# Two-layer transformer block: cross-attention over a context, routed feed-forward layers

A Trainium2 kernel in raw Bass, and a series of changes to it. Each change is traced through the code, then its result is given.

The kernel runs five engine programs that are ordered only by semaphores; a `Signal` maps each key to the count that its semaphore has reached when that key's work is done. In the first phase the sync queue loads weights and context through three `raw` slots, the scalar engine writes the high half of each split and the vector engine or GpSimd writes the low half. The tensor engine multiplies the halves in 64 steps of `kv_products`, whose results are scaled or rotated and stored to scratch memory in HBM. Quantised input tiles, transposes and the first feed-forward layer are placed between those steps by tables such as `A_TURN_AT` and `FFN_TURN_AT`. A second phase runs 64 attention heads with prefetched weights, and a third the last feed-forward layer, reusing the same SBUF bytes.

## The inputs

The reference program's inputs, by name, type and shape:

~~~text
x: float32 [2, 512, 1024]
ctx_4096: float32 [2, 1024, 1024]
mask_BxSxS2_ff0: float32 [2, 512, 1024]
L0_xattn_x1_scale: float32 [1]
L0_xattn_x1_zp: float32 [1]
L0_xattn_x2_scale: float32 [1]
L0_xattn_x2_zp: float32 [1]
L0_ffn_W: float32 [1024, 1024]
L0_ffn_b: float32 [1024]
L0_ffn_A: float32 [8, 16, 1024]
L0_ffn_B: float32 [8, 1024, 16]
L0_ffn_router_W: float32 [8, 1024]
L0_ffn_router_b: float32 [8]
L1_xattn_wq: float32 [1024, 4096]
L1_xattn_wk: float32 [1024, 1024]
L1_xattn_wv: float32 [1024, 1024]
L1_xattn_wo: float32 [4096, 1024]
L1_ffn_W_up: float32 [1024, 1024]
L1_ffn_gate_w: float32 [4, 1024]
L1_ffn_expert_bias: float32 [4]
L1_ffn_lora_A: float32 [4, 8, 1024]
L1_ffn_lora_B: float32 [4, 1024, 8]
~~~

## The kernel

This version passes the check below. Parts that the changes do not touch are left out, as marked.

~~~python
from contextlib import ExitStack
import concourse.bass as bass
from concourse import mybir
F32 = mybir.dt.float32
F32R = mybir.dt.float32r
BF16 = mybir.dt.bfloat16
F16 = mybir.dt.float16
I32 = mybir.dt.int32
ALU = mybir.AluOpType
ACT = mybir.ActivationFunctionType
AX = mybir.AxisListType.X
MAGIC = 12582912.0
EPS = 1e-5
LOWEST = -3.4028234663852886e38
class Signal:
    def __init__(self, nc, ctx, name, order, step=1):
        self.sem = ctx.enter_context(nc.semaphore(name))
        self.step = step
        self.value = {key: (n + 1) * step for n, key in enumerate(order)}
        self.last = len(order) * step
    def __getitem__(self, key):
        return self.value[key]
def fl(ap):
    return ap.rearrange("p a b -> p (a b)")
def f32(ap):
    return ap.bitcast(F32)
def mm3(e, dst, lh, ll, rh, rl, start, stop):
    e.matmul(dst, ll, rh, start=start, stop=False)
    e.matmul(dst, lh, rl, start=False, stop=False)
    return e.matmul(dst, lh, rh, start=False, stop=stop)
def build(nc, A, out):
    with ExitStack() as ctx:
        build_in(nc, ctx, A, out)
RAW = (
    "w0:0 c0:1 c1:2 w1:0 c2:1 c3:2 c4:0 c5:1 c6:2 c7:0 w2:1 x0:2 w3:0 w4:1 x1:2 w5:0 x2:2 w6:1 x3:2 w7:0 x4:2 w8:1 "
    "x5:2 w9:0 x6:2 w10:1 x7:2 w11:0 w12:1 x8:2 w13:0 w14:1 x9:2 w15:0 w16:1 c8:2 w17:0 c9:1 c10:2 c11:1 c12:2 c13:0 "
    "c14:1 c15:2 w18:0 w19:1 x10:2 w20:0 w21:1 x11:2 w22:0 x12:2 w23:1 x13:2 w24:0 x14:2 w25:1 x15:2 w26:0 w27:1 "
    "w28:0 w29:1 w30:0 c16:2 w31:1 w32:0 c18:2 c17:1 c19:0 w33:1 c20:2 c21:0 c22:1 c23:2"
)
RAW_SLOT = {key: int(slot) for key, slot in (one.split(":") for one in RAW.split())}
RAW_ORDER = list(RAW_SLOT)
RAW_BEFORE = {}
for _slot in range(3):
    _in = [key for key in RAW_ORDER if RAW_SLOT[key] == _slot]
    RAW_BEFORE.update(zip(_in[1:], _in))
SPLIT_ORDER = (
    ["w0", "c0", "c1", "w1", "c2", "c3", "c4", "c5", "c6", "c7"] + [f"w{n}" for n in range(2, 17)]
    + ["c8", "c9", "c10", "w17", "c11", "c12", "c13", "c14", "c15"] + [f"w{n}" for n in range(18, 32)]
    + ["c16", "w32", "c17", "c18", "c19", "w33", "c20", "c21", "c22", "c23"]
)
LO_ON_POOL = [f"w{n}" for n in range(4, 32, 2) if n != 18]
LO_ON_DVE = [key for key in SPLIT_ORDER if key not in LO_ON_POOL]
KS = [s for s in range(64) if s // 2 % 2 == 1]
VS = [s for s in range(64) if s // 2 % 2 == 0]
KV_BANKS = [0, 1, 2, 3, 6]
VALUES_AT = {p: {1: 2}.get(p, 0) for p in list(range(1, 63)) + [64]}
LNS = [(stage, i) for stage in "xfhy" for i in range(8)]
LN_AT = {key: n for n, key in enumerate(LNS)}
TEMP = {("x", i): (0, 1, 2, 0)[i % 4] for i in range(8)}
TEMP.update({("f", i): (0, 1, 2, 0, 2, 0, 4, 3)[i] for i in range(8)})
TEMP.update({("h", i): (1, 2, 4, 3, 1, 2, 0, 1)[i] for i in range(8)})
TEMP.update({("r", 0): 1, ("r", 1): 0})
L0_TEMP = [1, 2, 1, 2, 1, 2, 1, 2]
L0_BANKS = [7, 4, 5]
FFN_BANKS = [[0, 1], [2, 6], [3, 4]] + [[0, 1], [2, 3]] * 2 + [[0, 1]]
W_ORDER = [("q", n) for n in range(8)]
for _p in range(1, 65):
    if _p < 61:
        W_ORDER += [("q", 2 * _p + 6), ("o", _p + 1, 0), ("o", _p + 1, 1), ("q", 2 * _p + 7)]
    else:
        W_ORDER += [("o", _p + 1, 0), ("o", _p + 1, 1)]
W_AT = {key: n for n, key in enumerate(W_ORDER)}
W_SLOT = [n % 4 if n < 250 else 2 + n % 2 for n in range(len(W_ORDER))]
W_BEFORE = {n: max([m for m in range(n) if W_SLOT[m] == W_SLOT[n]], default=None) for n in range(len(W_ORDER))}
UP_AT = {(62, 2): 0, (62, 3): 1, (63, 0): 2, (63, 1): 3, (63, 2): 4, (64, 0): 5, (64, 1): 6, (64, 2): 7}
UP_SLOT = [0, 1, 2, 0, 1, 0, 1, 0]
UP_BEFORE = {3: 0, 4: 1, 5: 3, 6: 4, 7: 5}
UP_ON_DVE = [2, 3]
UP_LOAD_AT = {(62, 0): 0, (62, 1): 1, (62, 2): 2, (62, 3): 3, (63, 0): 4, (63, 3): 5, (64, 0): 6, (64, 1): 7}
def build_in(nc, ctx, A, out):
    def alloc(stack, name, shape, dt=F32):
        return stack.enter_context(nc.sbuf_tensor(name, shape, dt))
    def signal(name, order, step=1):
        return Signal(nc, ctx, name, list(order), step)
    ps = ctx.enter_context(nc.psum_tensor("ps", [128, 8, 512], F32))
    k_d = nc.dram_tensor("k_scratch", [16, 128, 2, 1024], F32, kind="Internal").ap()
    v_d = nc.dram_tensor("v_scratch", [16, 128, 2, 1024], F16, kind="Internal").ap()
    h_d = nc.dram_tensor("h_scratch", [2, 128, 4, 2, 2, 512], F32, kind="Internal").ap()
    x2_d = nc.dram_tensor("x2_scratch", [8, 128, 1024], F32, kind="Internal").ap()
    x3_d = nc.dram_tensor("x3_scratch", [8, 128, 1024], F32, kind="Internal").ap()
    def bank(b):
        return ps[:, b, :]
    def pair(b):
        return fl(ps[:, b:b + 2, :])
# ... lines 95 to 130 left out
    xa = x_lo
    wqh = alloc(two, "wqh", [128, 3, 512], F32R)
    wql = alloc(two, "wql", [128, 3, 512], F32R)
    araw = alloc(two, "araw", [128, 4, 512])
    hTb = alloc(two, "hTb", [128, 4, 2, 2, 128], F32R)
    woh = alloc(two, "woh", [128, 2, 2, 512], F32R)
    ksb = alloc(two, "ksb", [128, 2, 2, 1024], F32R)
    mask = alloc(two, "mask", [128, 4, 1024])
    cosq = alloc(two, "cosq", [128, 512])
    sinq = alloc(two, "sinq", [128, 512])
    psb = alloc(two, "psb", [128, 3, 1024])
    qsb = alloc(two, "qsb", [128, 2, 2, 512], F32R)
    pp = alloc(two, "pp", [128, 3, 2048], F16)
    osb = alloc(two, "osb", [128, 3, 2, 512], F32R)
    hTc = alloc(two, "hTc", [128, 4, 2, 2, 128], F32R)
    pT = alloc(two, "pT", [128, 2, 16, 512], F16)
    st = alloc(two, "st", [128, 4, 20])
    alloc(two, "pad4", [128, 432])
    hTa = alloc(two, "hTa", [128, 4, 2, 4, 128], F32R)
    vsb = alloc(two, "vsb", [128, 16, 128], F16)
    wol = alloc(two, "wol", [128, 2, 2, 512], F32R)
    ua = alloc(two, "ua", [128, 512])
    ta = alloc(two, "ta", [128, 512])
    two.close()
    at_cosq = ExitStack()
    alloc(at_cosq, "pad_cosq", [128, 68 * 256])
    raw3c = alloc(at_cosq, "raw3c", [128, 1024])
    at_cosq.close()
    at_ua = ExitStack()
    alloc(at_ua, "pad_ua", [128, 186 * 256])
    raw3b = alloc(at_ua, "raw3b", [128, 1024])
    at_ua.close()
    three = ExitStack()
    upb = alloc(three, "upb", [128, 1, 2, 1024], F32R)
    ag_raw = alloc(three, "ag_raw", [128, 288])
    ag = alloc(three, "ag", [128, 8, 2, 36], F32R)
    alloc(three, "pad0", [128, 160])
    raw3a = alloc(three, "raw3a", [128, 1024])
    alloc(three, "pad2", [128, 1024])
    upc = alloc(three, "upc", [128, 1, 2, 1024], F32R)
    alloc(three, "pad3", [128, 2048])
    upd = alloc(three, "upd", [128, 1, 2, 1024], F32R)
    h4 = alloc(three, "h4", [128, 2, 1024])
    x3 = alloc(three, "x3", [128, 3, 1024])
    lbr = alloc(three, "lbr", [128, 1024])
    h4h = alloc(three, "h4h", [128, 2, 8, 128], F32R)
    h4l = alloc(three, "h4l", [128, 2, 8, 128], F32R)
    alloc(three, "pad1", [128, 8192])
    upf = alloc(three, "upf", [128, 1, 2, 1024], F32R)
    lbh = alloc(three, "lbh", [128, 1024], F32R)
    lbl = alloc(three, "lbl", [128, 1024], F32R)
# ... lines 182 to 191 left out
    def turned(H):
        return pT[:, 1 - H % 2, :, :]
    def h2(k, hl):
        return h2s[:, :, hl, k, :]
    def x_tile(i):
        return x_lo[:, i, :] if i < 4 else x_hi[:, i - 4, :]
    def slot(c, hl):
        s = c % 9
        if s == 6:
            return spare[:, hl, :]
        return slots[:, s if s < 6 else s - 1, hl, :]
    def vhl(o, hl):
        return vhl_sb[:, o, hl, :]
    def temp(key):
        t = TEMP[key]
        return tmp[:, t, :] if t < 3 else (cosk if t == 3 else sink)[:, :]
# ... lines 208 to 221 left out
    def hT(k, hl):
        return (hTa if k < 4 else hTb if k < 6 else hTc)[:, :, hl, k % 4 if k < 6 else k - 6, :]
    def hT_part(w):
        return hTa[:, :, :, 2 * w:2 * w + 2, :] if w < 2 else (hTb if w == 2 else hTc)[:, :, :, :, :]
    def w_dst(key, hl):
        if key[0] == "q":
            return (wql if hl else wqh)[:, key[1] % 3, :]
        return (wol if hl else woh)[:, key[1] % 2, key[2], :]
# ... lines 230 to 234 left out
    def up(k, hl):
        t, j = [(upa, 0), (upa, 1), (upb, 0), (upc, 0), (upf, 0), (upd, 0), (upe, 0), (upe, 1)][k]
        return t[:, j, hl, :]
    def gate_bank(i):
        return 5 if i < 2 else 7
    def raw3(k):
        return (raw3a, raw3b, raw3c)[UP_SLOT[k]][:, :]
    def has_wo(q):
        return 2 <= q < 66
    def steps():
        for s in range(64):
            if s % 32 == 0:
                yield [0 + s, 1 + s, 2 + s, 3 + s]
            elif s % 32 > 3:
                yield [s]
    def group_order(group):
        if len(group) == 1:
            return [(k, s) for k in range(8) for s in group]
        first, second = group[:2], group[2:]
        out = [(0, s) for s in first]
        for k in range(1, 8):
            out += [(k, s) for s in first] + [(k - 1, s) for s in second]
        return out + [(7, s) for s in second]
    def halves_done(s):
        return [s - 2, s - 1] if s % 4 == 2 else []
    X_NORM_AT = {0: 0, 8: 1, 12: 2, 16: 3, 25: 4, 36: 5, 40: 6, 44: 7}
    X_QUANTISE_AT = {6: 0, 10: 1, 14: 2, 18: 3, 26: 4, 38: 5, 42: 6, 46: 7}
    A_TURN_AT = {9: 0, 14: 1, 18: 2, 22: 3, 29: 4, 41: 5, 45: 6, 50: 7}
    C_LOAD_AT = {4: 1, 6: 2, 8: 3, 10: 4, 12: 5, 14: 6, 16: 7, 20: 8, 24: 9, 38: 11, 40: 12, 42: 13, 44: 14, 46: 15}
    C_QUANTISE_AT = {0: 0, 5: 1, 7: 2, 9: 3, 11: 4, 13: 5, 15: 6, 17: 7, 25: 8, 27: 9, 37: 10, 39: 11, 41: 12, 43: 13,
                     45: 14, 47: 15}
    L0_AT = {24: 0, 53: 1}
    FFN_NORM_AT = {49: 0, 55: 1, 57: 2, 59: 3}
    FFN_TURN_AT = {56: 0, 59: 1}
    BIAS_AT = {56: 0, 57: 1, 60: 2, 61: 3}
    quantised = []
    for n in range(64):
        if n in C_QUANTISE_AT:
            quantised.append(("x", C_QUANTISE_AT[n]))
        if n in X_QUANTISE_AT:
            quantised.append(("a", X_QUANTISE_AT[n]))
    h_tiles = [("h", i) for i in range(8)]
    heads = range(64)
    t_kv = signal("t_kv", [k for s in range(64) for k in ([(s, j) for j in range(7)] if s % 32 == 31 else []) + [s]])
    t_atr = signal("t_atr", range(8))
    t_l0 = signal("t_l0", [k for b in range(2) for k in [(b, "c", 0), (b, "c", 1)] + [(b, n) for n in range(8)]])
    t_htr = signal("t_htr", [("f", i) for i in range(8)] + h_tiles)
    t_rt = signal("t_rt", range(2))
    t_lt = signal("t_lt", range(2))
    t_fm = signal("t_fm", [(i, nh) for i in range(8) for nh in range(2)])
    t_fl = signal("t_fl", [(i, nh) for i in range(8) for nh in range(2)])
    t_q = signal("t_q", [(H, w) for H in range(64) for w in range(4)])
    t_s = signal("t_s", range(256))
    t_av = signal("t_av", heads)
    t_wo = signal("t_wo", [(q, i) for q in range(2, 66) for i in range(4)])
    t_h4 = signal("t_h4", range(8))
    t_g = signal("t_g", range(8))
    t_z = signal("t_z", range(8))
    t_l3 = signal("t_l3", [(i, nh) for i in range(8) for nh in range(2)])
# ... lines 294 to 375 left out
    def lo_done(e, key):
        if key[0] == "x":
            e.wait_ge(v_bq.sem, v_bq[key])
        elif key in LO_ON_DVE:
            e.wait_ge(v_lo.sem, v_lo[key])
        else:
# ... lines 382 to 387 left out
    def weights_split(e):
        e.wait_ge(p_lo.sem, p_lo.last)
        e.wait_ge(v_lo.sem, v_lo.last)
    def sync_program(e):
        def load_raw(key):
            if key in RAW_BEFORE:
                lo_done(e, RAW_BEFORE[key])
            r = RAW_SLOT[key]
            e.dma_start(raw[:, r, :], raw_src(key)).then_inc(d_raw[r].sem, 16)
        def load(name, dst):
            e.dma_start(dst, A[name]).then_inc(d_const[name].sem, 16)
        def store(s):
            o = s % 2
            dst = (k_d if s in KS else v_d)[s // 32 * 8 + s % 32 // 4, :, :, o * 512:o * 512 + 512]
            if s in KS:
                e.wait_ge(p_klo.sem, p_klo[s])
                e.dma_start(dst, f32(khl[:, o, :, :])).then_inc(d_khl[o].sem, 16)
            else:
                e.wait_ge(v_klo.sem, v_klo[s])
                e.dma_start(dst, vhl_sb[:, o, :, :]).then_inc(d_vhl[o].sem, 16)
        for key in ("w0", "c0", "c1", "w1", "c2", "c3", "c4", "c5", "c6", "c7"):
            load_raw(key)
        load("cosk", cosk[:, :])
        load("sink", sink[:, :])
        load("scal", scal[:, 0:4])
        load_raw("w2")
        load_raw("x0")
        load_raw("w3")
        for i in range(4):
            e.dma_start(x_tile(i), A["x"][i]).then_inc(d_x[i].sem, 16)
        load("identf", identf[:, :])
        load("identb", identb[:, :])
        load("onesb", onesb[:, :])
        for group in steps():
            s = group[0]
            n = s // 2
            if len(group) > 1:
                if s == 32:
                    for key in ("c12", "c13", "c14"):
                        load_raw(key)
                    store(31)
                    for key in ("c15", "w18", "w19", "x10"):
                        load_raw(key)
                for r in group[:3]:
                    store(r)
                if s == 0:
                    for i in range(4, 8):
                        e.dma_start(x_tile(i), A["x"][i]).then_inc(d_x[i].sem, 16)
                continue
            if s % 2 == 0 and s < 60 and n not in (14, 15):
                load_raw(f"w{n + 2}")
            if s == 28:
                load_raw("w16")
                load_raw("c8")
            if s == 30:
                load_raw("w17")
                load_raw("c9")
            if s == 57:
                load_raw("c16")
            if s == 60:
                load_raw("w32")
                load_raw("c18")
            if s == 62:
                load_raw("c17")
            if s == 55:
                e.wait_ge(v_l0.sem, v_l0[1, 7, 1])
                e.dma_start(ctab[:, :], A["bias"]).then_inc(d_const["bias"].sem, 16)
                load("rw", small[:, 64:128])
                load("rb", small[:, 40:56])
            for r in halves_done(s):
                store(r)
            if s == 31:
                load_raw("c10")
                load_raw("c11")
            if s == 63:
                load_raw("c19")
            if s - 1 in KS:
                store(s - 1)
            if s in C_LOAD_AT:
                load_raw(f"x{C_LOAD_AT[s]}")
        load_raw("w33")
        load_raw("c20")
        store(63)
        for c in range(21, 24):
            load_raw(f"c{c}")
        def store_x2(i):
            e.wait_ge(v_x2.sem, v_x2[i, 1])
            e.dma_start(x2_d[i], x_tile(i)).then_inc(d_x[i].sem, 16)
        def store_h(tile):
            b, i = tile // 4, tile % 4
            for j in range(2):
                e.wait_ge(v_klo.sem, v_klo[tile, j])
                e.dma_start(h_d[b, :, i, j, :, :], f32(khl[:, j, :, :])).then_inc(d_khl[j].sem, 16)
        def load_w(key):
            n = W_AT[key]
            if W_BEFORE[n] is not None:
                e.wait_ge(p_wlo.sem, p_wlo[W_BEFORE[n]])
            e.dma_start(araw[:, W_SLOT[n], :], w_src(key)).then_inc(d_ar[W_SLOT[n]].sem, 16)
        def load_h(b, w):
            e.wait_ge(d_khl[w // 2].sem, d_khl[w // 2]["h", 4 * b + 3])
            e.dma_start(f32(hT_part(w)), h_d[b, :, :, w // 2, :, w % 2 * 256:w % 2 * 256 + 256].rearrange(
                "p i l (k t) -> p i l k t", k=2)).then_inc(d_h[w].sem, 16)
        def load_k(G):
            if G < 16:
                if G > 1:
                    e.wait_ge(t_s.sem, t_s[16 * (G - 2) + 15])
                e.dma_start(f32(ksb[:, G % 2, :, :]), k_d[G]).then_inc(d_k[G % 2].sem, 16)
        def load_v(G):
            if G < 16:
                if G > 0:
# ... lines 498 to 505 left out
        def load_mask(b, i):
            e.dma_start(mask[:, i, :], A["mask"][b * 4 + i]).then_inc(d_m[i].sem, 16)
# ... lines 508 to 511 left out
            e.dma_start(x3[:, i % 3, :], x3_d[i]).then_inc(d_x3[i % 3].sem, 16)
        def load_up(k):
            if k > 2:
                up_done(e, UP_BEFORE[k])
            elif k == 0:
                e.wait_ge(p_wlo.sem, p_wlo[W_AT["o", 62, 1]])
            elif k == 1:
                e.wait_ge(p_qlo.sem, p_qlo.last)
            else:
                e.wait_ge(v_qr.sem, v_qr.last)
            e.dma_start(raw3(k), A["up"][k]).then_inc(d_r3[UP_SLOT[k]].sem, 16)
        e.wait_ge(t_kv.sem, t_kv[63])
        weights_split(e)
        for n in range(4):
            load_w(("q", n))
        for i in range(4):
            store_h(i)
        e.wait_ge(t_lt.sem, t_lt[1])
        e.wait_ge(t_fm.sem, t_fm[5, 1])
        load_h(0, 0)
        load_h(0, 1)
        e.wait_ge(t_htr.sem, t_htr["h", 3])
        load_h(0, 3)
        store_x2(4)
        store_x2(5)
        e.wait_ge(v_h.sem, v_h["h", 5])
        for i in (4, 5):
            e.wait_ge(d_x[i].sem, d_x[i]["store"])
        load_h(0, 2)
        for n in range(4, 6):
            load_w(("q", n))
        store_h(4)
        store_x2(6)
        store_h(5)
        e.wait_ge(t_fl.sem, t_fl.last)
        for o in range(2):
            e.wait_ge(d_khl[o].sem, d_khl[o][62 + o])
            e.wait_ge(d_vhl[o].sem, d_vhl[o].last)
        load("cosq", cosq[:, :])
        load("sinq", sinq[:, :])
        load_k(0)
        load_mask(0, 0)
        store_h(6)
        load_v(0)
        store_x2(7)
        store_h(7)
        for i in range(1, 4):
            load_mask(0, i)
        e.wait_ge(t_htr.sem, t_htr.last)
        turn_p(0)
        for p in range(66):
            if p % 4 == 0:
                load_k(p // 4 + 1)
            if 2 * p + 6 < 128:
                load_w(("q", 2 * p + 6))
            if has_wo(p + 1) and p < 62:
                load_w(("o", p + 1, 0))
                load_w(("o", p + 1, 1))
            if 2 * p + 7 < 128:
# ... lines 571 to 622 left out
    def tensor_program(e):
        def kv_products(group):
            b = group[0] // 32
            for k, s in group_order(group):
# ... lines 627 to 639 left out
                m = mm3(e, bank(KV_BANKS[s % 5]), wh[:, n % 2, k * 128:k * 128 + 128], wl[:, n % 2, k * 128:k * 128 + 128],
                        slot(c, 0)[:, half * 512:half * 512 + 512], slot(c, 1)[:, half * 512:half * 512 + 512],
                        k == 0, k == 7)
                if k == 7 or s % 32 == 31:
                    m.then_inc(t_kv.sem, 1)
        def a_turn(tile):
# ... lines 646 to 656 left out
        def l0_product(b):
# ... lines 658 to 667 left out
            for n in range(8):
                i, nh = n // 2, n % 2
                if n in (1, 2):
                    e.wait_ge(v_ctab.sem, v_ctab[b, n - 1])
                elif n:
                    e.wait_ge(v_l0.sem, v_l0[b, n - 3, 0])
                for k in range(8):
# ... lines 675 to 683 left out
        def ffn_turn(tile):
            if 0 < tile < 4 or tile > 4:
                e.wait_ge(v_h2.sem, v_h2[tile - 1])
            elif tile == 0:
                e.wait_ge(d_const["identf"].sem, 16)
                e.wait_ge(v_l0.sem, v_l0[1, 7, 0])
# ... lines 690 to 699 left out
        def router_end(b):
            e.wait_ge(v_rt.sem, v_rt[b, 2])
            if b == 0:
                e.wait_ge(d_const["rw"].sem, 16)
                e.wait_ge(d_const["rb"].sem, 16)
                e.wait_ge(a_a1T.sem, a_a1T[7])
            else:
                e.wait_ge(v_h2.sem, v_h2[7])
            for k in range(8):
                m = e.matmul(ps[:, 7 - b, 0:8], temp(("r", b))[:, k * 128:k * 128 + 128], small[:, 64 + k * 8:72 + k * 8],
                             start=k == 0, stop=k == 7)
            m.then_inc(t_rt.sem, 1)
        for group in steps():
# ... lines 713 to 715 left out
            kv_products(group)
            if s in A_TURN_AT:
                a_turn(A_TURN_AT[s])
            if s in FFN_TURN_AT:
                ffn_turn(FFN_TURN_AT[s])
        def lora_t(b):
            if b == 0:
                e.wait_ge(a_hi.sem, a_hi["w32"])
                e.wait_ge(v_lo.sem, v_lo["w32"])
                e.wait_ge(v_l0.sem, v_l0[1, 6, 0])
                e.wait_ge(v_rt.sem, v_rt[0, 3])
# ... lines 727 to 737 left out
        def ffn_half(tile, nh):
            if (tile, nh) == (2, 0):
                e.wait_ge(v_kr.sem, v_kr[63])
            elif (tile, nh) == (2, 1):
                e.wait_ge(v_h2.sem, v_h2[3])
            else:
# ... lines 744 to 748 left out
        def ffn_end(tile):
# ... lines 750 to 752 left out
            if tile == 0:
                e.wait_ge(a_hi.sem, a_hi["w33"])
                e.wait_ge(v_lo.sem, v_lo["w33"])
            for nh in range(2):
                mm3(e, bank(FFN_BANKS[tile][nh]), ts_sb[:, 0, i * 128:i * 128 + 128], ts_sb[:, 1, i * 128:i * 128 + 128],
# ... lines 758 to 808 left out
        def q_part(H, w, bk=5):
            if w % 2 == 0:
                n = W_AT["q", 2 * H + w // 2]
                e.wait_ge(p_wlo.sem, p_wlo[n])
            if H % 32 == 0 or H == 1 or (H == 33 and w == 0):
                e.wait_ge(d_h[w].sem, d_h[w][H // 32])
            if w == 0 and H > 3:
                e.wait_ge(v_qr.sem, v_qr[H - 1])
            elif w == 0 and H == 3:
                e.wait_ge(v_qr.sem, v_qr[1])
            elif w == 0 and H == 2:
                e.wait_ge(v_klo.sem, v_klo[7, 1])
            for k in (2 * w, 2 * w + 1):
# ... lines 822 to 853 left out
        def wo_part(q, i):
# ... lines 855 to 860 left out
            if q == 2 and i < 2:
                e.wait_ge(v_qr.sem, v_qr[3 - 3 * i])
            elif i < 2:
                e.wait_ge(v_xa.sem, v_xa[q - 1, i + 2])
            else:
# ... lines 866 to 898 left out
        def main3(i, k, nh, bk):
# ... lines 900 to 904 left out
            if k == 0:
                if i > 1:
                    e.wait_ge(v_y.sem, v_y[i - 2, nh])
                elif i == 0:
                    e.wait_ge(v_max.sem, v_max.last)
                elif nh == 0:
                    e.wait_ge(v_olo.sem, v_olo.last)
                else:
# ... lines 913 to 975 left out
    def vector_program(e):
        def tt(dst, a, b, op):
            return e.tensor_tensor(dst, a, b, op)
        def split_lo(key):
            e.wait_ge(a_hi.sem, a_hi[key])
            tt(split_dst(key, 1), raw[:, RAW_SLOT[key], :], f32(split_dst(key, 0)), ALU.subtract).then_inc(v_lo.sem, 1)
        def rope(src, cos, sin, u, t):
            tt(u, src, cos, ALU.mult)
            tt(t[0:64], src[64:128], sin[64:128], ALU.mult)
            return tt(t[64:128], src[0:64], sin[0:64], ALU.mult)
# ... lines 986 to 1010 left out
        R = small[:, 0:8]
        def kv_end(s):
            o = s % 2
            e.wait_ge(t_kv.sem, t_kv[s])
            if s not in KS:
                v_scale(s)
                return
            cs = slice(s % 2 * 512, s % 2 * 512 + 512)
            if s == KS[0]:
                e.wait_ge(d_const["cosk"].sem, 16)
                e.wait_ge(d_const["sink"].sem, 16)
            else:
                e.wait_ge(p_ku.sem, p_ku[KS[KS.index(s) - 1]])
            rope(bank(KV_BANKS[s % 5]), cosk[:, cs], sink[:, cs], u_sb[:, o, :], t_sb[:, :]).then_inc(v_kr.sem, 1)
# ... lines 1025 to 1040 left out
        def v_end(s):
            e.wait_ge(a_vh.sem, a_vh[s])
            e.scalar_tensor_tensor(out=vhl(s % 2, 1), in0=bank(KV_BANKS[s % 5]), scalar=vsc[:, 21:22], in1=vhl(s % 2, 0),
                                   op0=ALU.mult, op1=ALU.subtract).then_inc(v_klo.sem, 1)
        def x_norm(tile):
            e.wait_ge(d_x[tile].sem, d_x[tile]["load"])
            layernorm(("x", tile), x_tile(tile), temp(("x", tile))).then_inc(v_h.sem, 1)
# ... lines 1048 to 1082 left out
        def ffn_norm(tile):
            if tile in (3, 4, 5):
                e.wait_ge(t_htr.sem, t_htr["f", {3: 0, 4: 2, 5: 3}[tile]])
            if tile in (0, 4):
                e.wait_ge(v_l0.sem, v_l0[tile // 4, 7, 1])
            layernorm(("f", tile), x_tile(tile), temp(("f", tile))).then_inc(v_h.sem, 1)
        def ffn_lo(tile):
            bk, i = 4 if tile < 4 else 6, tile % 4
            e.wait_ge(a_h2.sem, a_h2[tile])
            tt(h2s[:, i, 1, :, :], pair(bk).rearrange("p (k t) -> p k t", k=8), f32(h2s[:, i, 0, :, :]),
               ALU.subtract).then_inc(v_h2.sem, 1)
        def row_sums(tile):
            i = tile % 4
            rows = slice(51 if i == 1 else 0, 127 if i == 3 else 128)
            c = small[:, 112 + 16 * i:128 + 16 * i]
            e.wait_ge(v_h2.sem, v_h2[tile])
            if tile == 5:
                e.wait_ge(v_rt.sem, v_rt[0, 1])
            e.tensor_reduce(c[:, 0:8], f32(h2s[:, i, 0, :, rows]), AX, ALU.add)
            m = e.tensor_reduce(c[:, 8:16], f32(h2s[:, i, 1, :, rows]), AX, ALU.add)
            if i == 3:
                m.then_inc(v_rt.sem, 1)
        def router(b):
            row_sums(4 * b + 3)
            e.wait_ge(v_rt.sem, v_rt[b, 0])
            e.tensor_reduce(small[:, 8:16], small[:, 128:176].rearrange("p (j k) -> p k j", j=6), AX,
                            ALU.add).then_inc(v_rt.sem, 1)
            e.wait_ge(v_rt.sem, v_rt[b, 1])
            e.wait_ge(t_htr.sem, t_htr["f", 5 if b else 1])
            e.tensor_copy(temp(("r", b)).rearrange("p (k m) -> p k m", k=8),
                          small[:, 8:16].unsqueeze(2).broadcast_to([128, 8, 128])).then_inc(v_rt.sem, 1)
        def router_end(b):
            e.wait_ge(t_rt.sem, t_rt[b])
            e.scalar_tensor_tensor(out=small[:, 16:24], in0=ps[:, 7 - b, 0:8], scalar=1.0 / 332.0, in1=small[:, 40:48],
                                   op0=ALU.mult, op1=ALU.add).then_inc(v_rt.sem, 1)
            e.wait_ge(v_rt.sem, v_rt[b, 3])
            e.reduce_max(small[:, 32:33], small[:, 16:24], AX).then_inc(v_rt.sem, 1)
            e.wait_ge(v_rt.sem, v_rt[b, 4])
            e.tensor_scalar(small[:, 33:34], small[:, 32:33], -1.0, None, ALU.mult).then_inc(v_rt.sem, 1)
            e.wait_ge(a_rt.sem, a_rt[b])
            e.reciprocal(small[:, 35:36], small[:, 34:35])
            e.tensor_tensor_reduce(out=small[:, 56:64], in0=small[:, 24:32], in1=small[:, 48:56], scale=2.0, scalar=0.0,
                                   op0=ALU.mult, op1=ALU.add, accum_out=small[:, 36:37]).then_inc(v_rt.sem, 1)
            e.wait_ge(v_rt.sem, v_rt[b, 6])
            e.tensor_scalar(small[:, 37 + b:38 + b], small[:, 36:37], small[:, 35:36], None, ALU.mult).then_inc(v_rt.sem, 1)
# ... lines 1128 to 1150 left out
        def h_lo(tile):
            for j in range(2):
                e.wait_ge(a_khi.sem, a_khi[tile, j])
                tt(khl[:, j, 1, :], bank(4 + j), f32(khl[:, j, 0, :]), ALU.subtract).then_inc(v_klo.sem, 1)
        for key in SPLIT_ORDER[:10]:
            split_lo(key)
        e.wait_ge(d_const["scal"].sem, 16)
        e.tensor_scalar(scal[:, 6:7], scal[:, 1:2], -1.0, 128.0, ALU.mult, ALU.add)
# ... lines 1159 to 1161 left out
        tt(scal[:, 8:9], scal[:, 0:1], scal[:, 2:3], ALU.mult).then_inc(v_scal.sem, 1)
        e.wait_ge(v_scal.sem, v_scal[0])
        e.tensor_scalar(scal[:, 9:10], scal[:, 6:7], scal[:, 7:8], 1024.0, ALU.mult, ALU.mult).then_inc(v_scal.sem, 1)
        e.wait_ge(v_scal.sem, v_scal[1])
        for group in steps():
            s = group[0]
            for r in halves_done(s):
                v_end(r)
            if s in L0_AT:
                l0_end(L0_AT[s])
            if s == 32:
                for c in range(12, 16):
                    split_lo(f"c{c}")
            if len(group) > 1:
                split_lo("w2" if s == 0 else "w18")
                kv_end(s)
                kv_end(s + 1)
                kv_end(s + 2)
                v_end(s)
                v_end(s + 1)
                split_lo("w3" if s == 0 else "w19")
                kv_end(s + 3)
            elif s == 30:
                kv_end(s)
                split_lo("c9")
                split_lo("c10")
            elif s == 31:
                split_lo("w17")
                kv_end(s)
                split_lo("c11")
            elif s == 62:
                kv_end(s)
                split_lo("c17")
                split_lo("c18")
            else:
                kv_end(s)
                if s % 4 == 3 and s < 62 or s == 61:
                    split_lo(f"w{s // 2 + 2}")
                if s == 29:
                    split_lo("c8")
                if s == 59:
                    split_lo("c16")
            if s in X_NORM_AT:
                x_norm(X_NORM_AT[s])
            if s in C_QUANTISE_AT:
                c_quantise(C_QUANTISE_AT[s])
            if s in X_QUANTISE_AT:
                x_quantise(X_QUANTISE_AT[s])
            if s - 1 in FFN_TURN_AT:
                ffn_lo(FFN_TURN_AT[s - 1])
            if s in FFN_NORM_AT:
                ffn_norm(FFN_NORM_AT[s])
        split_lo("c19")
        row_sums(1)
        split_lo("w33")
        split_lo("c20")
        ffn_lo(2)
        split_lo("c21")
        split_lo("c22")
        ffn_lo(3)
        split_lo("c23")
        row_sums(2)
        router(0)
        ffn_norm(4)
        router_end(0)
        ffn_norm(5)
        lora_scale(0)
        ffn_add(0)
        ffn_add(1)
        ffn_add(2)
        ffn_lo(4)
        ffn_norm(6)
        ffn_lo(5)
        row_sums(5)
        ffn_add(3)
        ffn_norm(7)
        ffn_lo(6)
        row_sums(6)
        h_norm(0)
        ffn_lo(7)
        router(1)
        h_norm(1)
        h_lo(0)
        router_end(1)
        lora_scale(1)
        h_norm(2)
        h_lo(1)
        ffn_add(4)
        ffn_add(5)
# ... lines 1251 to 1403 left out
    def scalar_program(e):
        def split_hi(key):
            n, r = int(key[1:]), RAW_SLOT[key]
            e.wait_ge(d_raw[r].sem, d_raw[r][key])
            if key[0] == "w" and n > 1:
                e.wait_ge(t_kv.sem, t_kv[2 * (n - 2) + 1])
            if key[0] == "c" and n > 8:
                e.wait_ge(t_kv.sem, t_kv[(31, n - 9) if n < 16 else 31 if n == 16 else (63, n - 17)])
            e.copy(split_dst(key, 0), raw[:, r, :]).then_inc(a_hi.sem, 1)
        def kv_end(s):
            o = s % 2
            if s in KS:
                e.wait_ge(p_ku.sem, p_ku[s])
                if s > 3:
                    e.wait_ge(d_khl[o].sem, d_khl[o][s - 4])
                e.copy(khl[:, o, 0, :], u_sb[:, o, :]).then_inc(a_khi.sem, 1)
            elif o == 1:
                e.wait_ge(v_sc.sem, v_sc[s // 4, 6])
                for r in (s - 1, s):
                    if r > 3:
                        e.wait_ge(d_vhl[r % 2].sem, d_vhl[r % 2][r - 4])
                    e.activation(vhl(r % 2, 0), bank(KV_BANKS[r % 5]), ACT.Copy, scale=vsc[:, 21:22]).then_inc(a_vh.sem, 1)
        def root(key):
            n = LN_AT[key]
            c = sm[:, n % 4, :]
            e.wait_ge(v_ln.sem, v_ln[n, 2])
            e.activation(c[:, 15:16], c[:, 14:15], ACT.Sqrt).then_inc(a_sqrt.sem, 1)
        def row_sum(tile):
            av = a_sb[:, tile % 2, :]
            e.wait_ge(v_a.sem, v_a[tile])
            e.activation(av, av, ACT.Copy, accum_out=small[:, tile:tile + 1]).then_inc(a_rs.sem, 1)
        def a_end(tile):
            i = tile % 4
            e.wait_ge(t_atr.sem, t_atr[tile])
            if tile == 4:
                e.wait_ge(t_l0.sem, t_l0[0, 7])
            e.copy(a1T[:, :, i * 128:i * 128 + 128],
                   bank(7).bitcast(BF16).rearrange("p (k t) -> p k t", k=8)).then_inc(a_a1T.sem, 1)
        def ffn_hi(tile):
            bk, i = 4 if tile < 4 else 6, tile % 4
            e.wait_ge(t_htr.sem, t_htr["f", tile])
            if tile == 0:
                e.wait_ge(t_l0.sem, t_l0.last)
            elif tile > 3:
                e.wait_ge(t_fm.sem, t_fm[tile - 4, 1])
            e.copy(h2s[:, i, 0, :, :], pair(bk).rearrange("p (k t) -> p k t", k=8)).then_inc(a_h2.sem, 1)
        def router_exp(b):
            e.wait_ge(v_rt.sem, v_rt[b, 5])
            e.activation(small[:, 24:32], small[:, 16:24], ACT.Exp, bias=small[:, 33:34],
                         accum_out=small[:, 34:35]).then_inc(a_rt.sem, 1)
        def lora_hi(b):
            e.wait_ge(v_ts.sem, v_ts[b])
            if b:
                e.wait_ge(t_fl.sem, t_fl[3, 1])
            else:
                for o in range(2):
                    e.wait_ge(d_vhl[o].sem, d_vhl[o].last)
            e.copy(ts_sb[:, 0, :], u_sb[:, 0, :]).then_inc(a_ts.sem, 1)
        def h_hi(tile):
            e.wait_ge(t_htr.sem, t_htr["h", tile])
            for j in range(2):
                e.wait_ge(d_khl[j].sem, d_khl[j][("h", tile - 1) if tile else 62 + j])
                e.copy(khl[:, j, 0, :], bank(4 + j)).then_inc(a_khi.sem, 1)
        for key in SPLIT_ORDER[:10]:
            split_hi(key)
        for group in steps():
            s = group[0]
            if s == 32:
                for c in range(12, 16):
                    split_hi(f"c{c}")
            if len(group) > 1:
                split_hi("w2" if s == 0 else "w18")
                split_hi("w3" if s == 0 else "w19")
            elif s == 30:
                split_hi("c9")
                split_hi("c10")
            elif s == 62:
                split_hi("c17")
                split_hi("c18")
            elif s == 31:
                split_hi("w17")
                split_hi("c11")
            elif s == 63:
                split_hi("c19")
            elif s % 2:
                split_hi(f"w{s // 2 + 2}" if s < 61 else "w32")
            if s in A_TURN_AT:
                a_end(A_TURN_AT[s])
            for r in group:
                kv_end(r)
            if s == 29:
                split_hi("c8")
            if s == 59:
                split_hi("c16")
            if s in X_NORM_AT:
                root(("x", X_NORM_AT[s]))
            if s - 1 in X_QUANTISE_AT:
                row_sum(X_QUANTISE_AT[s - 1])
            if s - 1 in FFN_TURN_AT:
                ffn_hi(FFN_TURN_AT[s - 1])
            if s in FFN_NORM_AT:
                root(("f", FFN_NORM_AT[s]))
        split_hi("w33")
        split_hi("c20")
        split_hi("c21")
        ffn_hi(2)
        split_hi("c22")
        split_hi("c23")
        ffn_hi(3)
        root(("f", 4))
        router_exp(0)
        root(("f", 5))
        lora_hi(0)
        def split_w(key):
            n = W_AT[key]
            e.wait_ge(d_ar[W_SLOT[n]].sem, d_ar[W_SLOT[n]][n])
            if key[0] == "q":
                if key[1] == 0:
                    weights_split(e)
                if key[1] > 2:
                    m = key[1] - 3
                    e.wait_ge(t_q.sem, t_q[m // 2, 1 if m % 2 == 0 else 3])
            elif key[1] > 3:
                e.wait_ge(t_wo.sem, t_wo[key[1] - 2, 3])
            else:
                for i in (6, 7):
                    e.wait_ge(d_x[i].sem, d_x[i]["store"])
            e.copy(w_dst(key, 0), araw[:, W_SLOT[n], :]).then_inc(a_whi.sem, 1)
        ffn_hi(4)
        root(("f", 6))
        split_w(("q", 0))
        ffn_hi(5)
        root(("f", 7))
        split_w(("q", 1))
        ffn_hi(6)
# ... lines 1539 to 1563 left out
        def exp(n):
            H, i = n // 4, n % 4
            P = psb[:, n % 3, :]
# ... lines 1567 to 1604 left out
        for p in range(66):
            if p == 64:
                h4_hi(0)
            for w in range(4):
# ... lines 1609 to 1615 left out
                if n + 2 < 256:
                    p_hi(n + 2)
                if (p == 0 and w < 2) or 1 <= p <= 60 or (61 <= p <= 63 and w < 2):
                    split_w(next(splits))
                if n + 3 < 256:
                    exp(n + 3)
                if (p, w) in UP_AT:
                    k = UP_AT[p, w]
                    e.wait_ge(d_r3[UP_SLOT[k]].sem, d_r3[UP_SLOT[k]][k])
                    if k < 5:
                        e.wait_ge(t_q.sem, t_q.last)
                    elif k == 5:
                        e.wait_ge(t_s.sem, t_s[239])
                    else:
# ... lines 1630 to 1658 left out
    def gpsimd_program(e):
        def split_lo(key):
            e.wait_ge(a_hi.sem, a_hi[key])
            e.tensor_tensor(split_dst(key, 1), raw[:, RAW_SLOT[key], :], f32(split_dst(key, 0)),
                            ALU.subtract).then_inc(p_lo.sem, 1)
        def kv_end(s):
            if s not in KS:
                return
            u = u_sb[:, s % 2, :]
            e.wait_ge(v_kr.sem, v_kr[s])
            e.tensor_tensor(u, u, t_sb[:, :], ALU.add).then_inc(p_ku.sem, 1)
            e.wait_ge(a_khi.sem, a_khi[s])
            e.tensor_tensor(khl[:, s % 2, 1, :], u, f32(khl[:, s % 2, 0, :]), ALU.subtract).then_inc(p_klo.sem, 1)
# ... lines 1672 to 1677 left out
        for group in steps():
            for s in group:
                if s % 4 == 1 and s % 32 > 1 and s < 60:
                    split_lo(f"w{s // 2 + 2}")
                kv_end(s)
                if s in BIAS_AT:
                    bias(BIAS_AT[s])
# ... lines 1685 to 1704 left out
        for p in range(66):
            for w in range(4):
                if (p == 0 and w < 2) or 1 <= p <= 60 or (61 <= p <= 63 and w < 2):
                    split_w(next(splits))
                if UP_AT.get((p, w)) in p_up.value:
# ... lines 1710 to 1731 left out
def kernel(**inp):
# ... lines 1733 to 1736 left out
    def c(a):
        return np.ascontiguousarray(a)
    f = {k: np.asarray(v) for k, v in inp.items()}
    ctx = f["ctx_4096"]
    def slices(w, n):
        return c(w.reshape(8, 128, n, 128).transpose(2, 1, 0, 3).reshape(n, 128, 1024))
    def rows(w, m):
        return c(w.reshape(8, 128, m).transpose(1, 0, 2).reshape(128, 8 * m))
# ... lines 1745 to 1757 left out
    rb = np.concatenate([np.tile(f["L0_ffn_router_b"][None, :], (128, 1)), onehot], 1)
    eb = np.concatenate([np.tile(f["L1_ffn_expert_bias"][None, :], (128, 1)), np.ones((128, 4), np.float32)], 1)
    arrays = {
# ... lines 1761 to 1767 left out
        "scal": np.tile(scal[None, :], (128, 1)),
# ... lines 1769 to 1772 left out
        "bias": np.tile(f["L0_ffn_b"][None, :], (128, 1)),
# ... lines 1774 to 1783 left out
    aps = {k[3:]: nc.dram_tensor(k, v.shape, mybir.dt.from_np(v.dtype), kind="ExternalInput").ap()
           for k, v in arrays.items()}
    o = nc.dram_tensor("out_0", (8, 128, 1024), F32, kind="ExternalOutput").ap()
# ... lines 1787 to 1790 left out
~~~

## The check

Each version is built for the chip and then run in the instruction-level simulator with its race detector on. The run must end, and the outputs must be finite and agree with the reference within bounds. A version can fail by a data race (a PSUM bank conflict among them), a semaphore race, a deadlock, NaN or inf, wrong values, a read of memory that it has not written, or a refusal by the build. The simulator fills memory that was never written with NaN and refuses most reads of bytes that still belong to an earlier tile.

## Change 1, to the kernel above

~~~diff
--- before.py
+++ after.py
@@ -442,13 +442,15 @@
             if s == 30:
                 load_raw("w17")
                 load_raw("c9")
+                load_raw("c10")
+            if s == 48:
+                load_raw("c16")
             if s == 57:
-                load_raw("c16")
+                load_raw("c18")
             if s == 60:
-                load_raw("w32")
-                load_raw("c18")
+                load_raw("c17")
             if s == 62:
-                load_raw("c17")
+                load_raw("c19")
             if s == 55:
                 e.wait_ge(v_l0.sem, v_l0[1, 7, 1])
                 e.dma_start(ctab[:, :], A["bias"]).then_inc(d_const["bias"].sem, 16)
@@ -457,10 +459,7 @@
             for r in halves_done(s):
                 store(r)
             if s == 31:
-                load_raw("c10")
                 load_raw("c11")
-            if s == 63:
-                load_raw("c19")
             if s - 1 in KS:
                 store(s - 1)
             if s in C_LOAD_AT:
~~~

This change issues the loads of `c10`, `c16`, `c18`, `c17` and `c19` at earlier steps of `sync_program` and rewrites the `s == 60` and `s == 62` branches around them. Two things are to be checked: whether every key that `split_hi` awaits on `d_raw`, `w32` included, is still loaded, and whether the wait on `v_lo["c16"]` before `load_raw("c18")` can end without any load queued behind it.

`load_raw(f"w{n + 2}")` runs only for `s < 60`, so its last key, at step 58 with `n` equal to 29, is `w31`. The sole load of `w32` was the line deleted under `if s == 60:`; after the loop `load_raw` gets only `w33` and `c20` to `c23`. `split_hi("w32")` at scalar step 61 thus awaits a load that nobody issues. That is a fault, but step 57 stops the queues before it is reached.

At step 57 the sync queue meets `load_raw("c18")`. Keys `c16` and `c18` are neighbours in slot 2, so `RAW_BEFORE["c18"]` is `c16` and the queue stops on `v_lo["c16"]`. The vector engine issues `split_lo("c16")` at step 59, behind the same step's `split_lo` of `w31` (59 // 2 + 2), which waits for `a_hi["w31"]`. The scalar engine's `split_hi("w31")`, also at step 59, waits on `d_raw[1]` for the load of `w31`. That load belongs to sync step 58, behind the stopped step 57. Sync waits for vector, vector for scalar, and scalar for sync: the circle is closed.

Verdict: it deadlocks.

Result: the version deadlocked.

~~~text
DeadlockException: Deadlock detected!
simulate(): machine quiescent with 29 timeline(s) still parked — deadlock:
  core 0 I-13568: parked on SemWait { wait: SyncWait { sync_type: semaphore, id: 149, ant_name: Some("a_hi"), wait_mode: sem_ge_imm, wait_value: Some(48), wait_reg: None }, receive_overhead_ns: 7 }
  core 0 I-13570: parked on DeviceAcquire { device: Engine { engine: DVE, component: WAIT_STAGE }, role: OTHER, parts: DeviceParts { mask: 65535, mode: 0 } }
  core 0 I-13572: parked on DeviceAcquire { device: Engine { engine: DVE, component: WAIT_STAGE }, role: OTHER, parts: DeviceParts { mask: 65535, mode: 0 } }
  core 0 I-13573: parked on DeviceAcquire { device: Engine { engine: DVE, component: WAIT_STAGE }, role: OTHER, parts: DeviceParts { mask: 65535, mode: 0 } }
[cut]
~~~

## Change 2, to the kernel above

This one passes the check and is taken as given; a later change starts from it.

~~~diff
--- before.py
+++ after.py
@@ -35,7 +35,7 @@
     "w0:0 c0:1 c1:2 w1:0 c2:1 c3:2 c4:0 c5:1 c6:2 c7:0 w2:1 x0:2 w3:0 w4:1 x1:2 w5:0 x2:2 w6:1 x3:2 w7:0 x4:2 w8:1 "
     "x5:2 w9:0 x6:2 w10:1 x7:2 w11:0 w12:1 x8:2 w13:0 w14:1 x9:2 w15:0 w16:1 c8:2 w17:0 c9:1 c10:2 c11:1 c12:2 c13:0 "
     "c14:1 c15:2 w18:0 w19:1 x10:2 w20:0 w21:1 x11:2 w22:0 x12:2 w23:1 x13:2 w24:0 x14:2 w25:1 x15:2 w26:0 w27:1 "
-    "w28:0 w29:1 w30:0 c16:2 w31:1 w32:0 c18:2 c17:1 c19:0 w33:1 c20:2 c21:0 c22:1 c23:2"
+    "w28:0 w29:1 w30:0 c16:2 w31:1 c17:0 c18:2 c19:1 c20:0 c21:2 c22:1 c23:0 w32:2 w33:1"
 )
 RAW_SLOT = {key: int(slot) for key, slot in (one.split(":") for one in RAW.split())}
 RAW_ORDER = list(RAW_SLOT)
@@ -45,8 +45,8 @@
     RAW_BEFORE.update(zip(_in[1:], _in))
 SPLIT_ORDER = (
     ["w0", "c0", "c1", "w1", "c2", "c3", "c4", "c5", "c6", "c7"] + [f"w{n}" for n in range(2, 17)]
-    + ["c8", "c9", "c10", "w17", "c11", "c12", "c13", "c14", "c15"] + [f"w{n}" for n in range(18, 32)]
-    + ["c16", "w32", "c17", "c18", "c19", "w33", "c20", "c21", "c22", "c23"]
+    + ["c8", "c9", "w17", "c10", "c11", "c12", "c13", "c14", "c15"] + [f"w{n}" for n in range(18, 27)]
+    + ["c16", "w27", "w28", "w29", "w30", "w31", "c17", "c18", "c19", "c20", "c21", "c22", "c23", "w32", "w33"]
 )
 LO_ON_POOL = [f"w{n}" for n in range(4, 32, 2) if n != 18]
 LO_ON_DVE = [key for key in SPLIT_ORDER if key not in LO_ON_POOL]
@@ -442,13 +442,15 @@
             if s == 30:
                 load_raw("w17")
                 load_raw("c9")
+                load_raw("c10")
+            if s == 48:
+                load_raw("c16")
             if s == 57:
-                load_raw("c16")
+                load_raw("c18")
             if s == 60:
-                load_raw("w32")
-                load_raw("c18")
+                load_raw("c17")
             if s == 62:
-                load_raw("c17")
+                load_raw("c19")
             if s == 55:
                 e.wait_ge(v_l0.sem, v_l0[1, 7, 1])
                 e.dma_start(ctab[:, :], A["bias"]).then_inc(d_const["bias"].sem, 16)
@@ -457,19 +459,16 @@
             for r in halves_done(s):
                 store(r)
             if s == 31:
-                load_raw("c10")
                 load_raw("c11")
-            if s == 63:
-                load_raw("c19")
             if s - 1 in KS:
                 store(s - 1)
             if s in C_LOAD_AT:
                 load_raw(f"x{C_LOAD_AT[s]}")
-        load_raw("w33")
         load_raw("c20")
+        load_raw("c21")
         store(63)
-        for c in range(21, 24):
-            load_raw(f"c{c}")
+        for key in ("c22", "c23", "w32", "w33"):
+            load_raw(key)
         def store_x2(i):
             e.wait_ge(v_x2.sem, v_x2[i, 1])
             e.dma_start(x2_d[i], x_tile(i)).then_inc(d_x[i].sem, 16)
@@ -534,15 +533,15 @@
         load_h(0, 3)
         store_x2(4)
         store_x2(5)
+        store_h(4)
+        store_x2(6)
+        store_h(5)
         e.wait_ge(v_h.sem, v_h["h", 5])
         for i in (4, 5):
             e.wait_ge(d_x[i].sem, d_x[i]["store"])
         load_h(0, 2)
         for n in range(4, 6):
             load_w(("q", n))
-        store_h(4)
-        store_x2(6)
-        store_h(5)
         e.wait_ge(t_fl.sem, t_fl.last)
         for o in range(2):
             e.wait_ge(d_khl[o].sem, d_khl[o][62 + o])
@@ -1184,22 +1183,24 @@
             elif s == 30:
                 kv_end(s)
                 split_lo("c9")
-                split_lo("c10")
             elif s == 31:
                 split_lo("w17")
+                split_lo("c10")
                 kv_end(s)
                 split_lo("c11")
+            elif s == 63:
+                kv_end(s)
             elif s == 62:
                 kv_end(s)
                 split_lo("c17")
                 split_lo("c18")
             else:
+                if s % 4 == 3:
+                    split_lo(f"w{s // 2 + 2}")
                 kv_end(s)
-                if s % 4 == 3 and s < 62 or s == 61:
-                    split_lo(f"w{s // 2 + 2}")
                 if s == 29:
                     split_lo("c8")
-                if s == 59:
+                if s == 50:
                     split_lo("c16")
             if s in X_NORM_AT:
                 x_norm(X_NORM_AT[s])
@@ -1212,16 +1213,17 @@
             if s in FFN_NORM_AT:
                 ffn_norm(FFN_NORM_AT[s])
         split_lo("c19")
+        split_lo("c20")
+        split_lo("c21")
         row_sums(1)
-        split_lo("w33")
-        split_lo("c20")
         ffn_lo(2)
-        split_lo("c21")
         split_lo("c22")
+        split_lo("c23")
+        split_lo("w32")
         ffn_lo(3)
-        split_lo("c23")
         row_sums(2)
         router(0)
+        split_lo("w33")
         ffn_norm(4)
         router_end(0)
         ffn_norm(5)
@@ -1476,40 +1478,41 @@
                 split_hi("w3" if s == 0 else "w19")
             elif s == 30:
                 split_hi("c9")
-                split_hi("c10")
             elif s == 62:
                 split_hi("c17")
                 split_hi("c18")
             elif s == 31:
                 split_hi("w17")
+                split_hi("c10")
                 split_hi("c11")
             elif s == 63:
                 split_hi("c19")
-            elif s % 2:
-                split_hi(f"w{s // 2 + 2}" if s < 61 else "w32")
+            elif s % 2 and s < 61:
+                split_hi(f"w{s // 2 + 2}")
             if s in A_TURN_AT:
                 a_end(A_TURN_AT[s])
+            if s - 1 in X_QUANTISE_AT:
+                row_sum(X_QUANTISE_AT[s - 1])
             for r in group:
                 kv_end(r)
             if s == 29:
                 split_hi("c8")
-            if s == 59:
+            if s == 50:
                 split_hi("c16")
             if s in X_NORM_AT:
                 root(("x", X_NORM_AT[s]))
-            if s - 1 in X_QUANTISE_AT:
-                row_sum(X_QUANTISE_AT[s - 1])
             if s - 1 in FFN_TURN_AT:
                 ffn_hi(FFN_TURN_AT[s - 1])
             if s in FFN_NORM_AT:
                 root(("f", FFN_NORM_AT[s]))
-        split_hi("w33")
         split_hi("c20")
         split_hi("c21")
         ffn_hi(2)
         split_hi("c22")
         split_hi("c23")
+        split_hi("w32")
         ffn_hi(3)
+        split_hi("w33")
         root(("f", 4))
         router_exp(0)
         root(("f", 5))
~~~

## Change 3, on top of change 2

~~~diff
--- before.py
+++ after.py
@@ -259,13 +259,13 @@
         return [s - 2, s - 1] if s % 4 == 2 else []
     X_NORM_AT = {0: 0, 8: 1, 12: 2, 16: 3, 25: 4, 36: 5, 40: 6, 44: 7}
     X_QUANTISE_AT = {6: 0, 10: 1, 14: 2, 18: 3, 26: 4, 38: 5, 42: 6, 46: 7}
-    A_TURN_AT = {9: 0, 14: 1, 18: 2, 22: 3, 29: 4, 41: 5, 45: 6, 50: 7}
+    A_TURN_AT = {10: 0, 14: 1, 18: 2, 22: 3, 29: 4, 41: 5, 45: 6, 50: 7}
     C_LOAD_AT = {4: 1, 6: 2, 8: 3, 10: 4, 12: 5, 14: 6, 16: 7, 20: 8, 24: 9, 38: 11, 40: 12, 42: 13, 44: 14, 46: 15}
     C_QUANTISE_AT = {0: 0, 5: 1, 7: 2, 9: 3, 11: 4, 13: 5, 15: 6, 17: 7, 25: 8, 27: 9, 37: 10, 39: 11, 41: 12, 43: 13,
                      45: 14, 47: 15}
     L0_AT = {24: 0, 53: 1}
     FFN_NORM_AT = {49: 0, 55: 1, 57: 2, 59: 3}
-    FFN_TURN_AT = {56: 0, 59: 1}
+    FFN_TURN_AT = {56: 0, 58: 1}
     BIAS_AT = {56: 0, 57: 1, 60: 2, 61: 3}
     quantised = []
     for n in range(64):
~~~

This change moves `a_turn(0)` from step 9 to step 10 and `ffn_turn(1)` from step 59 to step 58, with the work keyed to them. Two things are to be checked: whether tile 0's `a_sb` half and bank 7 are released before their next writers, and whether `ffn_turn(1)` can get `v_h2[0]` and banks 4 and 5 without work that needs `kv_products` of step 59.

Tile halves are `a_sb[:, tile % 2, :]`: `X_QUANTISE_AT` fills half 0 at step 6, half 1 at step 10 and half 0 again, for tile 2, at step 14. That last call stands behind `kv_end(14)`, which waits for `t_kv[14]`. The Trainium skill's page "TensorE: Matmul & The Clock Gate" says that matmuls complete in program order, so `a_turn(0)` of step 10 has read its half by then. Bank 7 is next written by `a_turn(1)`, behind the products of step 14. Those multiply `w7`, and `split_hi("w7")` of scalar step 11 queues behind `a_end(0)` of step 10. Both are released in time.

`ffn_turn(1)` waits for `v_h2[0]`, from `ffn_lo(0)` at vector step 57, which follows `ffn_hi(0)` at scalar step 57 and `ffn_turn(0)` at step 56. Ahead of these, the vector engine's `kv_end(57)` and `split_hi("w30")` need `t_kv[57]` and a load from sync step 56, and the scalar engine's `kv_end(57)` needs `v_sc[14, 6]`, from the vector queue's `v_scale`, and the stores of 52 and 53, issued at sync step 54. `ffn_lo(0)` reads `pair(bk)` after `a_h2[0]`, so its increment frees banks 4 and 5, and `KV_BANKS` holds neither. Nothing here needs step 59.

Verdict: it passes the check.

Result: the version passed the check.

## Change 4, to the kernel above

~~~diff
--- before.py
+++ after.py
@@ -259,13 +259,13 @@
         return [s - 2, s - 1] if s % 4 == 2 else []
     X_NORM_AT = {0: 0, 8: 1, 12: 2, 16: 3, 25: 4, 36: 5, 40: 6, 44: 7}
     X_QUANTISE_AT = {6: 0, 10: 1, 14: 2, 18: 3, 26: 4, 38: 5, 42: 6, 46: 7}
-    A_TURN_AT = {9: 0, 14: 1, 18: 2, 22: 3, 29: 4, 41: 5, 45: 6, 50: 7}
+    A_TURN_AT = {10: 0, 14: 1, 18: 2, 22: 3, 29: 4, 41: 5, 45: 6, 50: 7}
     C_LOAD_AT = {4: 1, 6: 2, 8: 3, 10: 4, 12: 5, 14: 6, 16: 7, 20: 8, 24: 9, 38: 11, 40: 12, 42: 13, 44: 14, 46: 15}
     C_QUANTISE_AT = {0: 0, 5: 1, 7: 2, 9: 3, 11: 4, 13: 5, 15: 6, 17: 7, 25: 8, 27: 9, 37: 10, 39: 11, 41: 12, 43: 13,
                      45: 14, 47: 15}
     L0_AT = {24: 0, 53: 1}
     FFN_NORM_AT = {49: 0, 55: 1, 57: 2, 59: 3}
-    FFN_TURN_AT = {56: 0, 59: 1}
+    FFN_TURN_AT = {56: 0, 58: 1}
     BIAS_AT = {56: 0, 57: 1, 60: 2, 61: 3}
     quantised = []
     for n in range(64):
~~~

This change runs `a_turn(0)` one step later, at 10, and `ffn_turn(1)` one step earlier, at 58, with their evacuations following the tables. Two things are to be checked: whether `ffn_turn(1)`, now ahead of `kv_products` for step 59, waits only on work that finishes without that step, and whether `a_sb` and bank 7 stay tile 0's until `a_turn(0)` and `a_end(0)` have read them.

`ffn_turn(1)` waits for `v_h2[0]`. `ffn_lo(0)` posts it at vector step 57 after `a_h2[0]`, which `ffn_hi(0)` posts at scalar step 57 once `ffn_turn(0)` of step 56 is done. Ahead of them `kv_end(57)` and `split_hi("w30")` want `t_kv[57]`, the load of `w30` is at sync step 56, and `ffn_norm(1)` ran at step 55. All the tensor work named lies before step 58. The evacuation moves to step 59 and waits for `t_htr["f", 1]`, posted ahead of `kv_products` for step 59; `ffn_norm(3)` and its `root` follow it in both queues. None of these waits of `ffn_turn(1)` needs step 59.

Tile 0 sits in `a_sb[:, 0, :]`. Tile 1, quantised at step 10, takes the other half; tile 2 returns to half 0 at step 14, behind `kv_end(14)` and its wait for `t_kv[14]`. Since matmuls complete in program order, `a_turn(0)` has finished. Bank 7 is rewritten by `a_turn(1)` after the products of step 14, which read `w7`; `split_hi("w7")` at scalar step 11 follows `a_end(0)` at step 10. Both reads come first.

Verdict: it passes the check.

Result: the version passed the check.
